# A change to a kernel

A Trainium2 kernel in raw Bass. Each change is traced through the code before it is run; then its result is given, and at the end why.

## The inputs

The reference program's inputs, by name, type and shape:

~~~text
x: float32 [2, 1024, 256]
ctx_1024: float32 [2, 154, 256]
fside_Bx16xSxS2_0: float32 [2, 16, 1024, 154]
mask_Bx16xSxS2_bk1: bool [2, 16, 1024, 154]
L0_attn_W_to: float32 [128, 256]
L0_attn_log_decay: float32 [64]
L0_attn_frequencies: float32 [64]
L0_attn_W_from: float32 [256, 128]
L0_attn_ln1_g: float32 [256]
L0_attn_ln1_b: float32 [256]
L0_attn_ln3_g: float32 [256]
L0_attn_ln3_b: float32 [256]
L0_attn_W_ffn1: float32 [1024, 256]
L0_attn_b_ffn1: float32 [1024]
L0_attn_W_ffn2: float32 [256, 1024]
L0_attn_b_ffn2: float32 [256]
L0_xattn_Wq: float32 [256, 256]
L0_xattn_bq: float32 [256]
L0_xattn_Wk: float32 [256, 256]
L0_xattn_bk: float32 [256]
L0_xattn_Wv: float32 [256, 256]
L0_xattn_bv: float32 [256]
L0_xattn_Wo: float32 [256, 256]
L0_xattn_bo: float32 [256]
L0_ffn_w1: float32 [1024, 256]
L0_ffn_conv_w: float32 [1024, 1, 3]
L0_ffn_conv_b: float32 [1024]
L0_ffn_w2: float32 [256, 1024]
L1_attn_Q: float32 [64, 256, 16]
L1_attn_K: float32 [64, 256, 16]
L1_attn_V: float32 [64, 256, 16]
L1_attn_W: float32 [256, 64, 16]
L1_xattn_q_weights: float32 [256, 16, 64]
L1_xattn_k_weights: float32 [256, 16, 64]
L1_xattn_v_weights: float32 [256, 16, 64]
L1_xattn_g_weights: float32 [256, 16, 64]
L1_xattn_g_bias: float32 [16, 64]
L1_xattn_o_weights: float32 [16, 64, 256]
L1_xattn_o_bias: float32 [256]
L1_ffn_w_gate: float32 [768, 256]
L1_ffn_w_up: float32 [768, 256]
L1_ffn_w_down: float32 [256, 768]
~~~

## The kernel

This version passes the check below. Parts that the changes do not touch are left out, as marked.

~~~python
from contextlib import ExitStack
import numpy as np
import concourse.bass as bass
from concourse import mybir
F32 = mybir.dt.float32
F32R = mybir.dt.float32r
BF16 = mybir.dt.bfloat16
U8 = mybir.dt.uint8
ALU = mybir.AluOpType
ACT = mybir.ActivationFunctionType
AX = mybir.AxisListType
P = 128
B, S, D = 2, 1024, 256
N = B * S
NT = N // P
BT = S // P
DC = D // P
S2 = 154
H = 16
F = 64
MAGIC = 12582912.0
# ... lines 22 to 32 left out
class Arrival:
    def __init__(self, group, count):
        self.sem, self.count = group.sem, count
class Stage:
    def __init__(self, prog, name, n=1, fence=True):
        self.prog, self.name, self.n, self.fence = prog, name, n, fence
        self.queue = {e: [] for e in ENGINES}
        self.signals = dict.fromkeys(ENGINES, 0)
        prog.stages.append(self)
        self.debug = {}
    def step(self, eng, fn, *waits, mark=None):
        self.queue[eng].append((waits, fn, None, mark))
        self.signals[eng] += 1
        return Token(self, eng, self.signals[eng])
    def join(self):
        for e in ENGINES:
            self.queue[e].append((dict(self.signals), None, None, "join"))
    def group(self, name):
        return Group(self.prog.sem(name), self)
    def dma(self, eng, group, fn, *waits):
        group.count += 1
        self.queue[eng].append((waits, fn, group, None))
    def pe(self, fn, *w):
        return self.step("pe", fn, *w)
    def act(self, fn, *w, mark=None):
        return self.step("act", fn, *w, mark=mark)
    def dve(self, fn, *w, mark=None):
        return self.step("dve", fn, *w, mark=mark)
    def pool(self, fn, *w):
        return self.step("pool", fn, *w)
# ... lines 63 to 86 left out
class Program:
    def __init__(self, nc, ctx):
        self.nc, self.ctx, self.stages, self.names = nc, ctx, [], 0
        self.progress = {e: self.sem("progress_" + e) for e in ENGINES}
        self.alone = {e: self.sem("alone_" + e) for e in ENGINES}
    def sem(self, name):
        self.names += 1
        return self.ctx.enter_context(self.nc.semaphore(f"{name}_{self.names}"))
# ... lines 95 to 107 left out
        before = None
# ... lines 109 to 121 left out
    def body(self, name, eng, s, i):
        waited = {}
# ... lines 124 to 131 left out
        for waits, fn, group, mark in s.queue[name]:
            if mark == "join":
                for other in ENGINES:
                    if waits[other]:
                        eng.wait_ge(self.progress[other], s.base[other] + i * s.signals[other] + waits[other])
# ... lines 137 to 141 left out
            for w in waits:
# ... lines 143 to 148 left out
                if isinstance(w, Group):
                    here = w.stage is s
                    value = 16 * w.count * ((i + 1) if here else w.stage.n)
                    if waited.get(id(w)):
# ... lines 153 to 160 left out
                if waited.get(key, -1) >= at:
# ... lines 162 to 177 left out
            else:
                last.then_inc(group.sem, 16)
def build(nc, a, out):
    ctx = ExitStack()
    with ctx:
        ctx.enter_context(nc.allow_non_contiguous_dma(reason="small vectors, read as columns"))
        pr = Program(nc, ctx)
        def sb(name, shape, dt=F32, scope=None):
            return (scope or ctx).enter_context(nc.sbuf_tensor(name, shape, dt))
        def rows(x, n=P):
            return bass.AP(x.tensor, x.offset, [[0, n], [1, x.shape[-1]]])
        def cols(t, start, n):
            return t[:, bass.ds(start, n)]
        PS = ctx.enter_context(nc.psum_tensor("PS", [P, 8, 512], F32))
        X = sb("X", [P, NT * D])
        XT = sb("XT", [P, DC, N])
        ident = sb("ident", [P, P])
        identb = sb("identb", [P, P], BF16)
        ones = sb("ones", [P, P])
        neghalf = sb("neghalf", [P, 1])
        LANES = 4
# ... lines 199 to 204 left out
        s0 = Stage(pr, "constants")
        g_x = s0.group("load_x")
        s0.dma("sp", g_x, lambda e, i: e.dma_start(X[:, :].rearrange("p (t d) -> p t d", d=D),
                                                   a["x"].rearrange("b (t p) d -> p (b t) d", p=P)))
        z = s0.pool(lambda e, i: e.memset(ident[:, :], 0.0))
        dg = s0.pool(lambda e, i: e.affine_select(out=ident[:, :], in_=ident[:, :], compare_op=ALU.not_equal, fill=1.0,
                                                  base=0, pattern=[[-1, P]], channel_multiplier=1), z)
        s0.pool(lambda e, i: e.memset(ones[:, :], 1.0))
# ... lines 213 to 219 stand in the diff
            last = None
            for n, k in enumerate(range(0, len(src), split)):
                bank = banks[n % len(banks)]
                part = src[k:k + split]
                ps = PS[:, bank, :] if dt == F32 else PS[:, bank, :].bitcast(BF16)
                width = int(np.prod(part[0].shape[1:]))
                def tr(e, i, part=part, ps=ps, width=width):
                    for q, x in enumerate(part):
                        m = e.transpose(ps[0:width, q * P:q * P + x.shape[0]], x, idn[0:x.shape[0], 0:x.shape[0]])
# ... lines 229 to 237 stand in the diff
            rl_, xl, s6, m2, rs = r4[:, lane, :], xs4[:, lane, :], st6[:, lane, :], mv[:, lane, :], rstd[:, lane, :]
            t = st.dve(lambda e, i: e.bn_stats(s6, rl_), t)
            yield True
            t = st.dve(lambda e, i: e.bn_aggr(m2, s6), t, mark="alone")
            yield True
            t = st.pool(lambda e, i: e.tensor_scalar(rs[:, 0:1], m2[:, 1:2], 1e-5, None, ALU.add), t)
            t = st.pool(lambda e, i: e.tensor_tensor(rs[:, 1:2], rs[:, 0:1], neghalf[:, :], ALU.pow), t)
            yield True
            return st.dve(lambda e, i: e.tensor_scalar(xl, rl_, m2[:, 0:1], rs[:, 1:2], ALU.subtract, ALU.mult), t, *waits)
        def turned(st, lane, t, *waits):
            def tr(e, i):
                for c in range(DC):
                    m = e.transpose(PS[:, 7 - lane, c * P:(c + 1) * P], xs4[:, lane, c * P:(c + 1) * P], ident[:, :])
                return m
            return st.pe(tr, t, *waits)
        def put(st, lane, t, tile):
            return st.act(lambda e, i: e.copy(XT[:, :, bass.ds(tile(i) * P, P)], PS[:, 7 - lane, 0:D].rearrange("p (c q) -> p c q", c=DC)), t, mark="alone")
        def norm(st, lane, t, tile, end=None):
            t = yield from scaled(st, lane, t)
            st.pool(lambda e, i: e.tensor_copy(cols(X, tile(i) * D, D), xs4[:, lane, :]), t)
            yield True
            t = turned(st, lane, t)
            yield True
            t = put(st, lane, t, tile)
# ... lines 262 to 267 stand in the diff
            W2T = sb("W2T", [P, 8, D], scope=sc)
            wtT = sb("wtT", [P, DC, P], scope=sc)
            wfT = sb("wfT", [P, D], scope=sc)
            vr = sb("vr", [P, S], scope=sc)
            vi = sb("vi", [P, S], scope=sc)
            lnc = sb("lnc", [P, 8], scope=sc)
# ... lines 274 to 319 stand in the diff
                t = turned(st, lane, t)
                yield True
                for c in range(DC):
                    ta = st.act(lambda e, i, c=c: e.activation(XT[:, c, bass.ds(tile(i) * P, P)], PS[:, 7 - lane, c * P:(c + 1) * P], ACT.Identity,
                                                          scale=lnc[:, g + c:g + c + 1], bias=lnc[:, g + 2 + c:g + 3 + c]), t)
                if end is not None:
                    end[lane] = ta
                yield True
            st = Stage(pr, "first norm", NT // LANES)
            def first_norm(st, lane):
                T = lambda i: i * LANES + lane
                t = st.dve(lambda e, i: e.tensor_copy(r4[:, lane, :], cols(X, T(i) * D, D)))
                yield from affine_flip(st, lane, t, T, 0)
            abreast(*[first_norm(st, lane) for lane in range(LANES)])
            st = Stage(pr, "spectral input")
            for k in range(2):
                def mm(e, i, k=k):
                    for b in range(B):
                        for part in range(2):
                            for c in range(DC):
                                m = e.matmul(PS[b * F:(b + 1) * F, 2 * part + k, :], wtT[:, c, part * F:(part + 1) * F],
# ... lines 341 to 389 left out
            def down(st, b, tile, made, added):
                at = lambda i: cols(X, (tile(i) + b * BT) * D, D)
                tx = st.pool(lambda e, i: e.tensor_tensor(at(i), at(i), b2s[:, :], ALU.add), added[b])
                def mm(e, i):
                    for k in range(8):
                        m = e.matmul(PS[:, b, 0:D], hT[:, k, b, :], W2T[:, k, :], start=k == 0, stop=k == 7)
# ... lines 396 to 398 left out
                t = st.dve(lambda e, i: e.scalar_tensor_tensor(r4[:, b, :], PS[:, b, 0:D], 0.1, at(i), ALU.mult, ALU.add), t, tx)
                yield True
                yield from norm(st, b, t, lambda i: tile(i) + b * BT)
            def network(st, tile):
                added, ends, free = {}, {}, [None] * 3
                yield from side_by_side(*[from_spectrum(st, b, tile, added, ends) for b in range(B)])
                for k in range(8):
                    def mm(e, i, k=k):
                        for c in range(DC):
                            x = XT[:, c, :].rearrange("p (b s) -> p b s", b=B)[:, :, bass.ds(tile(i) * P, P)]
                            m = e.matmul(PS[:, 2 + k % 3, 0:B * P].rearrange("p (b s) -> p b s", b=B), W1T[:, c, k * P:(k + 1) * P], x, start=c == 0, stop=c == DC - 1)
                        return m
                    t = st.pe(mm, free[k % 3], *ends.values())
                    free[k % 3] = st.act(lambda e, i, k=k: e.activation(hT[:, k, :, :].rearrange("p b q -> p (b q)"), PS[:, 2 + k % 3, 0:B * P], ACT.Gelu, bias=b1c[:, k:k + 1]), t)
# ... lines 413 to 419 stand in the diff
            for n, _ in enumerate(recurrence(st, lambda i: i + 1)):
                if n % 3 == 2:
                    next(rest, None)
            for _ in rest:
                pass
# ... lines 425 to 450 stand in the diff
            with ExitStack() as sc:
                kT = sb(name + "kT", [P, B, 2, S2], scope=sc)
                Kbds = [sb(f"{name}Kbd{b}", [P, M, hp * S2], scope=sc) for b in range(B)]
                Vms = [sb(f"{name}Vm{b}", [P, H, P], scope=sc) for b in range(B)]
                nvt = 4 if dv == 16 else 8
                Vts = [sb(f"{name}Vt{b}", [P, nvt, P], scope=sc) for b in range(B)]
                hm = sb(name + "hm", [P, hp], scope=sc)
                qT = sb(name + "qT", [P, M, P], scope=sc)
                sS = sb(name + "S", [P, H, S2], scope=sc)
                nm = sb(name + "nm", [P, H], scope=sc)
# ... lines 461 to 464 left out
                PT = sb(name + "PT", [P, 20, P], scope=sc)
# ... lines 466 to 468 left out
                if bias is not None:
                    bs = sb(name + "bs", [P, H, S2], scope=sc)
                    mk = sb(name + "mk", [P, H, S2], U8, scope=sc)
# ... lines 472 to 492 left out
                def values_of(st, b, used):
# ... lines 494 to 497 left out
                    for k in range(0, E, 512):
                        w = min(512, E)
                        bank = 4 + 2 * ((k // 512 + b) % 2)
                        def mv_(e, i, k=k, w=w, bank=bank):
                            for tail in range(2):
                                n = KT if tail else P
                                lo = b * S2 + tail * P
# ... lines 505 to 512 left out
                        for j in range(hp):
                            dst = Vm[:, h0 + j:h0 + nh:hp, j * dv:(j + 1) * dv]
                            src = PS[:, bank, 0:w].rearrange("p (m j v) -> p m j v", j=hp, v=dv)[:, :, j, :]
# ... lines 516 to 520 left out
                        for h in range(h0, h0 + nh):
                            blk = h // 4 if dv == 16 else h // hp
                            j = h % 4
                            dst = Vt[32 * j:32 * j + KT, blk, (h % hp) * dv:(h % hp + 1) * dv]
                            src = PS[0:KT, bank + 1, (h - h0) * dv:(h - h0 + 1) * dv]
# ... lines 526 to 538 left out
                def batch(b):
                    Kbd, Vm, Vt = Kbds[b], Vms[b], Vts[b]
                    def fetch(st, tile, group, *waits):
                        st.dma("sp", group, lambda e, i: e.dma_start(bs[:, :, :], bias[b, :, bass.ds(tile(i) * P, P), :].rearrange("h q k -> q h k")), *waits)
                        st.dma("sp", group, lambda e, i: e.dma_start(mk[:, :, :], mask[b, :, bass.ds(tile(i) * P, P), :].rearrange("h q k -> q h k")), *waits)
                    halves = range((M + 3) // 4)
                    def project(st, tile, W, dst, hf, bank, evac, *waits):
# ... lines 546 to 551 left out
                        t = st.pe(mm, *waits)
# ... lines 553 to 557 left out
                    def probabilities(st, tile, carry, ready=None, after=None):
                        tq, free, last = {}, [None] * 3, {}
# ... lines 560 to 566 left out
                        def scores(n, m, j, w):
                            bank = 1 + n % 3
                            h0 = m * hp + j
                            src = PS[:, bank, 0:w * S2]
# ... lines 571 to 574 left out
                                t = free[n % 3] = last["bias"] = st.dve(lambda e, i: e.tensor_tensor(own.rearrange("p h k -> p (h k)"), src, bb, ALU.add), t, ready)
# ... lines 576 to 605 left out
                    def result(st, tile, carry, before=None):
                        free, pts, tg, ty = {}, [], {}, []
# ... lines 608 to 610 left out
                        def turn(n):
# ... lines 612 to 620 left out
                            dst = PT[:, 4 * n:4 * n + 4, :].rearrange("p n q -> p (n q)")
# ... lines 622 to 626 left out
                        def values(hf):
# ... lines 628 to 642 left out
                            dst = yT[:, ms, :].rearrange("p m q -> p (m q)")
# ... lines 644 to 647 left out
                        def out_():
                            T = lambda i: tile(i) + b * BT
# ... lines 650 to 662 left out
                        if before:
                            scale, flipx = settle(st, before, carry)
# ... lines 665 to 667 left out
                    def settle(st, tile, carry):
                        T = lambda i: tile(i) + b * BT
                        def scale():
# ... lines 671 to 684 left out
                for b in range(B):
# ... lines 686 to 699 left out
                    else:
                        carry = {}
                        _, _, result0, settle0 = steps[b - 1]
# ... lines 703 to 705 left out
                    st = Stage(pr, name + " second tile")
                    carry = {}
                    weave(result(st, lambda i: 0, carry), probabilities(st, lambda i: 1, carry, at(lambda i: 4), more(st, lambda i: 2)), lead=2)
                    st = Stage(pr, name + " attention", BT - 3)
                    carry = {}
                    weave(result(st, lambda i: i + 1, carry, lambda i: i), probabilities(st, lambda i: i + 2, carry, at(lambda i: 2 * i + 6), more(st, lambda i: i + 3)), *pace)
                    st = Stage(pr, name + " last tiles")
                    carry = {}
                    weave(result(st, lambda i: BT - 2, carry, lambda i: BT - 3), probabilities(st, lambda i: BT - 1, carry, at(lambda i: 2 * BT)), lead=2)
                fetch, probabilities, result, settle = steps[B - 1]
                st = Stage(pr, name + " last tile")
                carry = {}
# ... lines 718 to 780 stand in the diff
                t3 = st.dve(lambda e, i: e.tensor_scalar(sc4[:, 3:4], sc4[:, 0:1], wcol, 1.0 / 127.0, ALU.mult, ALU.mult), t)
                return st.dve(lambda e, i: e.tensor_scalar(sc4[:, 2:3], sc4[:, 1:2], 127.0, None, ALU.mult), t2), t3
            def spread(st, t, col, bank):
                t = st.dve(lambda e, i: e.tensor_scalar(dqb[:, :], ones[:, :], col, None, ALU.mult), t)
                return st.pe(lambda e, i: e.matmul(PS[:, bank, 0:P], dqb[:, :], ident[:, :], start=True, stop=True), t)
            WIDE = 2
            am = sb("am", [P, WIDE], scope=sc)
# ... lines 788 to 792 left out
            def row_scale(st, t, lane, wcol):
# ... lines 794 to 796 left out
                t2 = st.dve(lambda e, i: e.reciprocal(sc4[:, 1:2], sc4[:, 0:1]), t)
                t3 = st.dve(lambda e, i: e.tensor_scalar(sc4[:, 3:4], sc4[:, 0:1], wcol, 1.0 / 127.0, ALU.mult, ALU.mult), t)
                yield True
                return st.dve(lambda e, i: e.tensor_scalar(sc4[:, 2:3], sc4[:, 1:2], 127.0, None, ALU.mult), t2), t3
# ... lines 801 to 806 left out
            def first_product(st, b, lane, held, q):
# ... lines 808 to 827 left out
                for hf in range(2):
                    bank = 2 * lane + hf
                    def mm(e, i, hf=hf, bank=bank):
                        for n in range(4):
                            k = hf * 4 + n
                            for c in range(DC):
                                m = e.matmul(PS[:, bank, n * P:(n + 1) * P], w1i[:, c, k * P:(k + 1) * P], xiT[:, lane, c, :], start=c == 0, stop=c == DC - 1)
# ... lines 835 to 837 left out
                    ends.append(st.dve(lambda e, i, hf=hf, bank=bank: e.tensor_tensor(hb[:, hf * 4:hf * 4 + 4, b, bass.ds(1 + tl(i) * P, P)], PS[:, bank, :].rearrange("p (k q) -> p k q", q=P),
                                                                                     bass.AP(rsb, lane * P, [[WIDE * P, P], [0, 4], [1, P]]), ALU.mult), t, tsb))
                held[lane] = tuple(ends)
                yield True
            for b in range(B):
                st = Stage(pr, "ternary first product", BT // (2 * WIDE))
                held = {}
                for q in range(0, 2 * WIDE, WIDE):
                    abreast(*[first_product(st, b, lane, held, q + lane) for lane in range(WIDE)])
            hs = sb("hs", [P, EC, 512], scope=sc)
            cv = sb("cv", [P, 4, 512], scope=sc)
            hq = sb("hq", [P, WIDE, EC, P], BF16, scope=sc)
# ... lines 850 to 858 stand in the diff
                free[k % 4] = st.act(lambda e, i: e.activation(hs[:, k, :], y, ACT.Silu), t)
                yield True
            def second_product(st, b, lane, q, start, ends):
                banks = slice(2 * lane, 2 * lane + 2)
                def tr(e, i):
                    for k in range(EC):
                        m = e.transpose(PS[:, 2 * lane + k // 4, (k % 4) * P:(k % 4 + 1) * P], hs[:, k, q * P:(q + 1) * P], ident[:, :])
# ... lines 866 to 868 left out
                t = st.dve(lambda e, i: e.tensor_reduce(am[:, lane:lane + 1], PS[:, banks, :], AX.XY, ALU.max, apply_absolute_value=True), t)
                yield True
                ts, td = yield from row_scale(st, t, lane, wsc[:, 3:4])
# ... lines 872 to 874 left out
                t = st.dve(lambda e, i: e.tensor_tensor(hm_[:, lane, :, :], hs[:, :, q * P:(q + 1) * P], bass.AP(rsb, lane * P, [[WIDE * P, P], [0, EC], [1, P]]), ALU.mult), t)
                yield True
                t = st.dve(lambda e, i: e.tensor_scalar(hq[:, lane, :, :], hm_[:, lane, :, :], MAGIC, MAGIC, ALU.add, ALU.subtract), t)
                yield True
                def mm(e, i):
                    for k in range(EC):
                        m = e.matmul(PS[:, 4 + lane, D:2 * D], hq[:, lane, k, :], w2i[:, k, :], start=k == 0, stop=k == EC - 1)
# ... lines 882 to 884 left out
                T = lambda i: i * 4 + q + b * BT
                t = st.dve(lambda e, i: e.scalar_tensor_tensor(r4[:, lane, :], PS[:, 4 + lane, D:2 * D], s4[:, lane, 3:4], cols(X, T(i) * D, D), ALU.mult, ALU.add), t)
                yield True
                yield from norm(st, lane, t, T, ends)
            def lane_of(st, b, lane, start):
                ends = {}
                for q in range(lane, 4, WIDE):
                    yield from second_product(st, b, lane, q, ends.get(lane, start), ends)
            for b in range(B):
                st = Stage(pr, "convolution", S // 512)
                free = {}
                for k in range(0, EC, 4):
                    abreast(*[convolve(st, b, k + n, free) for n in range(4)])
# ... lines 898 to 903 stand in the diff
            WzT = sb("WzT", [P, HP, D], scope=sc)
            def output(st, b, lane, ys):
                T = lambda i: i * LANES + lane + b * BT
                t = st.act(lambda e, i: e.copy(ys.rearrange("p (h q) -> p h q", h=HP), YT[:, :, bass.ds((i * LANES + lane) * P, P)]))
                yield True
                def mm(e, i):
                    for p in range(HP):
# ... lines 911 to 914 left out
                t = st.dve(lambda e, i: e.scalar_tensor_tensor(r4[:, lane, :], PS[:, lane, 0:D], 1.0 / 16, cols(X, T(i) * D, D), ALU.mult, ALU.add), t)
                yield True
                yield from norm(st, lane, t, T)
            with ExitStack() as inner:
                wqkv = [sb(f"w{k}T", [P, DC, H * 64], scope=inner) for k in "qkv"]
                with ExitStack() as lo:
                    raw = [sb(f"w{k}raw", [64, D * H], scope=lo) for k in "qkv"]
                    wz = sb("wz", [P, DC, 64 * H], scope=lo)
                    wzp = sb("wzp", [P, DC, 64 * H], scope=lo)
# ... lines 924 to 929 left out
                    def prep(k, c, hf, bank):
# ... lines 931 to 936 left out
                        dst = wqkv[k][:, c, hf * 512:(hf + 1) * 512]
# ... lines 938 to 973 left out
                def prepare(st, b, pair, u, carry):
                    free = {6: carry.get(6), 7: carry.get(7)}
                    read = carry.get("read" + u["name"])
# ... lines 977 to 979 left out
                    ready = []
# ... lines 981 to 983 left out
                    def weights():
                        for k in range(3):
                            tw.append(st.act(lambda e, i, k=k: e.copy(wp[:, k, :, :], wqkv[k][:, :, bass.ds(pair(i) * P, P)]), carry.get("projected")))
                    def project(k, blk):
# ... lines 988 to 997 left out
                        for h in range(2):
                            src = PS[h * 64:h * 64 + 64, bank, :]
# ... lines 1000 to 1043 left out
                def attend(st, b, pair, u, carry):
                    free = carry.setdefault("free", [None] * 4)
                    used = carry.setdefault("used", [[] for _ in range(6)])
                    ready = [carry.get("maxima"), carry.get("values")]
# ... lines 1048 to 1050 left out
                    def scores(qb, j, n):
                        c0 = max(0, (j - 4 * qb) * P)
                        q0, q1 = qb * 512 + c0, (qb + 1) * 512
                        for h in range(2):
# ... lines 1055 to 1066 left out
                            dst, src = sp_[:, qb, h, o], px[:, slot, o]
                            used[slot] = []
                        return [held[0], held[1]]
                    def add(qb, j, n, ts):
                        c0 = max(0, (j - 4 * qb) * P)
                        for h in range(2):
                            adder = (st.pool, st.dve)[h]
                            slot, before = 2 * (n % 3) + h, 2 * ((n - 1) % 3) + h
                            dst, src, one = sp_[:, qb, h, c0:512], px[:, slot, c0:512], px[:, before, c0:512]
# ... lines 1076 to 1098 left out
                    def turn(qb, j):
                        ts = scores(qb, j, state["n"])
                        if waiting:
                            add(*waiting[-1])
# ... lines 1103 to 1106 left out
                    def close(qb):
                        add(*waiting[-1])
                        while waiting:
                            ty = values(*waiting.pop(0), state["y"])
                        def mm(e, i):
                            for h in range(2):
                                m = e.matmul(PS[h * 64:(h + 1) * 64, 5, :], ones[:, 0:64], sp_[:, qb, h, :], start=True, stop=True)
                            return m
                        t = summed[qb] = st.pe(mm, sums[0], sums[1], carry.get("l"))
                        dst = lambda i: YT[:, bass.ds(pair(i), 1), qb * 512:(qb + 1) * 512].rearrange("p o q -> p (o q)")
                        carry["y"] = state["y"] = st.act(lambda e, i: e.copy(dst(i), PS[:, 4, :]), ty)
                        while carry["later"]:
                            carry["later"].pop(0)()
                        pieces = []
                        def invert(c):
                            pieces.append(st.dve(lambda e, i: e.reciprocal(rc[:, c * P:(c + 1) * P], PS[:, 5, c * P:(c + 1) * P]), t, carry.get("rc") if c == 0 else None))
                        def finish():
                            invert(3)
                            carry["l"] = pieces[-1]
                            carry["rc"] = st.pool(lambda e, i: e.tensor_tensor(dst(i), dst(i), rc, ALU.mult), pieces[-1], y)
                        y = state["y"]
                        carry["later"] += [lambda c=c: invert(c) for c in range(3)] + [finish]
                        carry["read" + u["name"]] = ty
                        carry["n"] = state["n"]
# ... lines 1131 to 1155 left out
        def cross_attention_1(sc):
# ... lines 1157 to 1159 left out
            bor = sb("x1bo", [P, D], scope=sc)
# ... lines 1161 to 1168 left out
            cross("x1", 64, lambda c, m: w["q"][:, c, m * P:(m + 1) * P], lambda c, m: w["k"][:, c, m * P:(m + 1) * P],
                  lambda c, k, n: w["v"][:, c, k:k + n], lambda m: wo[:, m, :], None, None, None, None, bor,
                  gate=(lambda c, m: w["g"][:, c, m * P:(m + 1) * P], gcol),
                  bias=a["fside_Bx16xSxS2_0"], mask=a["mask_Bx16xSxS2_bk1"], qscale=0.125, pace=(4, 2))
        with ExitStack() as sc:
            cross_attention_1(sc)
        IC = 6
        QMAX = 32767.0
        def swiglu_network(sc):
            wT = {k: sb(f"f{k}T", [P, DC, IC * P], scope=sc) for k in ("gate", "up")}
            wdT = sb("fdownT", [P, IC, D], scope=sc)
            with ExitStack() as lo:
                raw = {k: sb("f" + k, [P, IC * D], scope=lo) for k in ("gate", "up", "down")}
# ... lines 1182 to 1232 left out
            free = [None] * 4
            n = 0
            for s, k, dst in ((0, "up", U), (1, "gate", G)):
                for m in range(IC):
# ... lines 1237 to 1242 left out
                    ta = st.act(lambda e, i, m=m, dst=dst, bank=bank: e.copy(dst[:, m, bass.ds(i * 512, 512)], PS[:, bank, :]), t)
                    free[bank] = st.dve(lambda e, i, n=n, bank=bank: e.tensor_reduce(mx[:, n:n + 1], PS[:, bank, :], AX.X, ALU.max, apply_absolute_value=True), ta)
                    n += 1
                tm = st.dve(lambda e, i, s=s: e.tensor_reduce(mx[:, 12 + s:13 + s], mx[:, s * IC:(s + 1) * IC], AX.X, ALU.max), free[bank])
# ... lines 1247 to 1274 left out
            def down(st, lane):
                T = lambda i: i * LANES + lane
# ... lines 1277 to 1321 left out
~~~

## The check

Each version is built for the chip and then run in the instruction-level simulator with its race detector on. The run must end, and the outputs must be finite and agree with the reference within bounds. A version can fail by a data race, a semaphore race, a deadlock, NaN or inf, wrong values, a read of memory that it has not written, or a refusal by the build. The simulator fills memory that was never written with NaN and refuses most reads of bytes that still belong to an earlier tile.

## Change 1, to the kernel above

~~~diff
--- before.py
+++ after.py
@@ -213,7 +213,7 @@
         s0.pool(lambda e, i: e.memset(neghalf[:, :], -0.5))
         s0.dve(lambda e, i: e.tensor_copy(identb[:, :], ident[:, :]), dg)
         s0.dve(lambda e, i: e.tensor_copy(r, X[:, 0:D]), g_x)
-        def flip(st, src, dst, waits=(), banks=(6, 7), split=4):
+        def flip(st, src, dst, waits=(), banks=(6, 7), split=4, dve=True):
             dt = src[0].dtype
             idn = ident if dt == F32 else identb
             read = {}
@@ -229,9 +229,9 @@
                     return m
                 t = st.pe(tr, *waits, read.get(bank))
                 d = dst[n]
-                cp = (lambda e, i, d=d, ps=ps, m=len(part), w=width: e.copy(d, ps[0:w, 0:m * P])) if n % 2 else \
+                cp = (lambda e, i, d=d, ps=ps, m=len(part), w=width: e.copy(d, ps[0:w, 0:m * P])) if n % 2 or not dve else \
                      (lambda e, i, d=d, ps=ps, m=len(part), w=width: e.tensor_copy(d, ps[0:w, 0:m * P]))
-                read[bank] = st.act(cp, t) if n % 2 else st.dve(cp, t)
+                read[bank] = st.act(cp, t) if n % 2 or not dve else st.dve(cp, t)
                 last = (last or []) + [read[bank]]
             return last
         def scaled(st, lane, t, *waits):
@@ -262,6 +262,18 @@
             if end is not None:
                 end[lane] = t
             yield True
+        EC = 8
+        KT = S2 - P
+        ctxT = sb("ctxT", [P, DC, B * S2])
+        magic = sb("magic", [P, 2])
+        early = ctx.enter_context(ExitStack())
+        x0T = {k: sb("x0" + k + "T", [P, DC, D], scope=early) for k in ("Wq", "Wk", "Wv", "Wo")}
+        x0col = sb("x0col", [P, 6], scope=early)
+        x0bv = sb("x0bv", [P, D], scope=early)
+        x0bo = sb("x0bo", [P, D], scope=early)
+        w1i = sb("w1i", [P, DC, EC * P], BF16, scope=early)
+        w2i = sb("w2i", [P, EC, D], BF16, scope=early)
+        wsc = sb("wsc", [P, 8], scope=early)
         sc = ExitStack()
         with sc:
             W1T = sb("W1T", [P, DC, 4 * D], scope=sc)
@@ -274,46 +286,59 @@
             b1c = sb("b1c", [P, 8], scope=sc)
             b2r = sb("b2r", [P, D], scope=sc)
             par = sb("par", [P, 16], scope=sc)
-            lo = ExitStack()
-            with lo:
-                w1 = sb("w1", [P, 8, D], scope=lo)
-                w2 = sb("w2", [P, 2, 4 * D], scope=lo)
-                wt = sb("wt", [P, D], scope=lo)
-                wf = sb("wf", [P, 2, P], scope=lo)
-                st = Stage(pr, "spectral weights")
-                g = st.group("load_spectral")
-                st.dma("sp", g, lambda e, i: e.dma_start(wt[:, :], a["L0_attn_W_to"]))
-                st.dma("sp", g, lambda e, i: e.dma_start(wf[:, :, :], a["L0_attn_W_from"].rearrange("(c p) f -> p c f", p=P)))
-                st.dma("sp", g, lambda e, i: e.dma_start(w1[:, :, :], a["L0_attn_W_ffn1"].rearrange("(c p) d -> p c d", p=P)))
-                st.dma("sp", g, lambda e, i: e.dma_start(w2[:, :, :], a["L0_attn_W_ffn2"].rearrange("(c p) d -> p c d", p=P)))
-                st.dma("sp", g, lambda e, i: e.dma_start(b2r[:, :], rows(a["L0_attn_b_ffn2"])))
-                for k, nm in enumerate(("ln1_g", "ln1_b", "ln3_g", "ln3_b")):
-                    st.dma("act", g, lambda e, i, k=k, nm=nm: e.dma_start(
-                        lnc[:, 2 * k:2 * k + 2], a["L0_attn_" + nm].rearrange("(c p) -> p c", p=P)))
-                st.dma("act", g, lambda e, i: e.dma_start(b1c[:, :], a["L0_attn_b_ffn1"].rearrange("(c p) -> p c", p=P)))
-                for b in range(B):
-                    for k, nm in enumerate(("log_decay", "frequencies")):
-                        st.dma("act", g, lambda e, i, k=k, nm=nm, b=b: e.dma_start(
-                            par[b * F:(b + 1) * F, k:k + 1], a["L0_attn_" + nm].rearrange("(f o) -> f o", o=1)))
-                flip(st, [wt[:, 0:P], wt[:, P:D]], [wtT[:, :, :].rearrange("p c f -> p (c f)")], (g,))
-                flip(st, [wf[:, c, :] for c in range(2)], [wfT[:, :]], (g,), banks=(5,))
-                flip(st, [w1[:, c, d * P:(d + 1) * P] for d in range(DC) for c in range(8)],
-                     [W1T[:, d, k * 512:(k + 1) * 512] for d in range(DC) for k in range(2)], (g,), banks=(3, 4))
-                flip(st, [w2[:, c, k * P:(k + 1) * P] for k in range(8) for c in range(2)],
-                     [W2T[:, k:k + 2, :].rearrange("p k d -> p (k d)") for k in range(0, 8, 2)], (g,), banks=(1, 2))
-                t = st.act(lambda e, i: e.activation(par[:, 2:3], par[:, 0:1], ACT.Sigmoid), g)
-                t = st.act(lambda e, i: e.activation(par[:, 3:4], par[:, 1:2], ACT.Tanh), g)
-                t = st.dve(lambda e, i: e.tensor_scalar(par[:, 13:14], par[:, 3:4], 0.1, None, ALU.mult), t)
-                t = st.dve(lambda e, i: e.tensor_scalar(par[:, 14:15], par[:, 13:14], float(np.pi / 2), None, ALU.add), t)
-                t = st.act(lambda e, i: e.activation(par[:, 4:5], par[:, 13:14], ACT.Sin), t)
-                t = st.act(lambda e, i: e.activation(par[:, 5:6], par[:, 14:15], ACT.Sin), t)
-                t = st.dve(lambda e, i: e.reciprocal(par[:, 6:7], par[:, 5:6]), t)
-                t = st.dve(lambda e, i: e.tensor_tensor(par[:, 7:8], par[:, 4:5], par[:, 6:7], ALU.mult), t)
-                st.dve(lambda e, i: e.tensor_tensor(par[:, 8:9], par[:, 2:3], par[:, 5:6], ALU.mult))
-                st.dve(lambda e, i: e.tensor_scalar(par[:, 9:10], par[:, 5:6], 0.1, None, ALU.mult))
-                st.dve(lambda e, i: e.tensor_scalar(par[:, 10:11], par[:, 4:5], -0.1, None, ALU.mult))
-                st.dve(lambda e, i: e.tensor_scalar(par[:, 11:12], par[:, 4:5], 0.1, None, ALU.mult))
-                st.dve(lambda e, i: e.tensor_scalar(par[:, 12:13], par[:, 7:8], -1.0, None, ALU.mult), t)
+            w1 = sb("w1", [P, 8, D], scope=sc)
+            w2 = sb("w2", [P, 2, 4 * D], scope=sc)
+            wt = sb("wt", [P, D], scope=sc)
+            wf = sb("wf", [P, 2, P], scope=sc)
+            cm = sb("cm", [P, B, D], scope=sc)
+            ct = sb("ct", [P, B, D], scope=sc)
+            x0raw = {k: sb("x0" + k, [P, DC, D], scope=sc) for k in x0T}
+            wr = [sb("t1", [P, EC * D], scope=sc), sb("t2", [P, DC * EC * P], scope=sc)]
+            wi = [sb("t1i", [P, EC * D], BF16, scope=sc), sb("t2i", [P, DC * EC * P], BF16, scope=sc)]
+            wj = sb("wj", [P, EC * D], scope=sc)
+            st = Stage(pr, "spectral weights")
+            g = st.group("load_spectral")
+            st.dma("sp", g, lambda e, i: e.dma_start(wt[:, :], a["L0_attn_W_to"]))
+            st.dma("sp", g, lambda e, i: e.dma_start(wf[:, :, :], a["L0_attn_W_from"].rearrange("(c p) f -> p c f", p=P)))
+            g_ffn, g_ctx, g_x0, g_tern = (st.group("load_" + k) for k in ("gelu", "context", "cross0", "ternary"))
+            st.dma("sp", g_ffn, lambda e, i: e.dma_start(w1[:, :, :], a["L0_attn_W_ffn1"].rearrange("(c p) d -> p c d", p=P)))
+            st.dma("sp", g_ffn, lambda e, i: e.dma_start(w2[:, :, :], a["L0_attn_W_ffn2"].rearrange("(c p) d -> p c d", p=P)))
+            st.dma("sp", g_ctx, lambda e, i: e.dma_start(cm[:, :, :], a["ctx_1024"][:, 0:P, :].rearrange("b k d -> k b d")))
+            st.dma("sp", g_ctx, lambda e, i: e.dma_start(ct[0:KT, :, :], a["ctx_1024"][:, P:S2, :].rearrange("b k d -> k b d")))
+            for k in x0T:
+                st.dma("sp", g_x0, lambda e, i, k=k: e.dma_start(x0raw[k][:, :, :], a["L0_xattn_" + k].rearrange("(c p) d -> p c d", p=P)))
+            st.dma("sp", g_tern, lambda e, i: e.dma_start(wr[0][:, :].rearrange("p (c d) -> p c d", c=EC), a["L0_ffn_w1"].rearrange("(c p) d -> p c d", p=P)))
+            st.dma("sp", g_tern, lambda e, i: e.dma_start(wr[1][:, :].rearrange("p (c d) -> p c d", c=DC), a["L0_ffn_w2"].rearrange("(c p) d -> p c d", p=P)))
+            st.dma("act", g, lambda e, i: e.dma_start(b2r[:, :], rows(a["L0_attn_b_ffn2"])))
+            for k, nm in enumerate(("ln1_g", "ln1_b", "ln3_g", "ln3_b")):
+                st.dma("act", g, lambda e, i, k=k, nm=nm: e.dma_start(
+                    lnc[:, 2 * k:2 * k + 2], a["L0_attn_" + nm].rearrange("(c p) -> p c", p=P)))
+            st.dma("act", g, lambda e, i: e.dma_start(b1c[:, :], a["L0_attn_b_ffn1"].rearrange("(c p) -> p c", p=P)))
+            for b in range(B):
+                for k, nm in enumerate(("log_decay", "frequencies")):
+                    st.dma("act", g, lambda e, i, k=k, nm=nm, b=b: e.dma_start(
+                        par[b * F:(b + 1) * F, k:k + 1], a["L0_attn_" + nm].rearrange("(f o) -> f o", o=1)))
+            st.dma("act", g_x0, lambda e, i: e.dma_start(x0bv[:, :], rows(a["L0_xattn_bv"])))
+            st.dma("act", g_x0, lambda e, i: e.dma_start(x0bo[:, :], rows(a["L0_xattn_bo"])))
+            st.dma("act", g_x0, lambda e, i: e.dma_start(x0col[:, 0:2], a["L0_xattn_bq"].rearrange("(c p) -> p c", p=P)))
+            st.dma("act", g_x0, lambda e, i: e.dma_start(x0col[:, 2:4], a["L0_xattn_bk"].rearrange("(c p) -> p c", p=P)))
+            flip(st, [wt[:, 0:P], wt[:, P:D]], [wtT[:, :, :].rearrange("p c f -> p (c f)")], (g,))
+            flip(st, [wf[:, c, :] for c in range(2)], [wfT[:, :]], (g,), banks=(5,))
+            st.dve(lambda e, i: e.memset(magic[:, 0:1], MAGIC))
+            st.dve(lambda e, i: e.memset(magic[:, 1:2], -MAGIC))
+            t = st.act(lambda e, i: e.activation(par[:, 2:3], par[:, 0:1], ACT.Sigmoid), g)
+            t = st.act(lambda e, i: e.activation(par[:, 3:4], par[:, 1:2], ACT.Tanh), g)
+            t = st.dve(lambda e, i: e.tensor_scalar(par[:, 13:14], par[:, 3:4], 0.1, None, ALU.mult), t)
+            t = st.dve(lambda e, i: e.tensor_scalar(par[:, 14:15], par[:, 13:14], float(np.pi / 2), None, ALU.add), t)
+            t = st.act(lambda e, i: e.activation(par[:, 4:5], par[:, 13:14], ACT.Sin), t)
+            t = st.act(lambda e, i: e.activation(par[:, 5:6], par[:, 14:15], ACT.Sin), t)
+            t = st.dve(lambda e, i: e.reciprocal(par[:, 6:7], par[:, 5:6]), t)
+            t = st.dve(lambda e, i: e.tensor_tensor(par[:, 7:8], par[:, 4:5], par[:, 6:7], ALU.mult), t)
+            st.dve(lambda e, i: e.tensor_tensor(par[:, 8:9], par[:, 2:3], par[:, 5:6], ALU.mult))
+            st.dve(lambda e, i: e.tensor_scalar(par[:, 9:10], par[:, 5:6], 0.1, None, ALU.mult))
+            st.dve(lambda e, i: e.tensor_scalar(par[:, 10:11], par[:, 4:5], -0.1, None, ALU.mult))
+            st.dve(lambda e, i: e.tensor_scalar(par[:, 11:12], par[:, 4:5], 0.1, None, ALU.mult))
+            st.dve(lambda e, i: e.tensor_scalar(par[:, 12:13], par[:, 7:8], -1.0, None, ALU.mult), t)
             def affine_flip(st, lane, t, tile, g, end=None):
                 t = yield from scaled(st, lane, t)
                 yield True
@@ -413,7 +438,52 @@
                     yield True
                 yield from side_by_side(*[down(st, b, tile, free, added) for b in range(B)])
             st = Stage(pr, "recurrence, first chunk")
+            def beside(st):
+                flip(st, [w1[:, c, d * P:(d + 1) * P] for d in range(DC) for c in range(8)],
+                     [W1T[:, d, k * 512:(k + 1) * 512] for d in range(DC) for k in range(2)], (g_ffn,), banks=(3, 4), dve=False)
+                flip(st, [w2[:, c, k * P:(k + 1) * P] for k in range(8) for c in range(2)],
+                     [W2T[:, k:k + 2, :].rearrange("p k d -> p (k d)") for k in range(0, 8, 2)], (g_ffn,), banks=(1, 2), dve=False)
+                t = None
+                for n in range(2):
+                    t = st.act(lambda e, i, n=n: e.activation(wj[:, :], wr[n][:, :], ACT.Abs, accum_out=wsc[:, n:n + 1]), g_tern, t)
+                tm = st.pe(lambda e, i: e.matmul(PS[:, 0, 0:2], ones[:, :], wsc[:, 0:2], start=True, stop=True), t)
+                flip(st, [cm[:, b, c * P:(c + 1) * P] for b in range(B) for c in range(DC)],
+                     [ctxT[:, :, b * S2:b * S2 + P] for b in range(B)], (g_ctx,), banks=(6, 7), split=2, dve=False)
+                def tails(e, i):
+                    for b in range(B):
+                        for c in range(DC):
+                            m = e.transpose(PS[:, 5, (b * DC + c) * 32:(b * DC + c) * 32 + KT], ct[0:KT, b, c * P:(c + 1) * P], ident[0:KT, 0:KT])
+                    return m
+                t = st.pe(tails, g_ctx)
+                for b in range(B):
+                    t5 = st.act(lambda e, i, b=b: e.copy(ctxT[:, :, b * S2 + P:(b + 1) * S2],
+                                                         PS[:, 5, b * 64:b * 64 + 64].rearrange("p (c k) -> p c k", c=DC)[:, :, 0:KT]), t)
+                st.act(lambda e, i: e.mul(x0col[:, 4:6], x0col[:, 0:2], 0.25), g_x0)
+                for _ in range(30):
+                    yield True
+                t = st.dve(lambda e, i: e.tensor_scalar(wsc[:, 2:4], PS[:, 0, 0:2], 1.0 / (D * EC * P), 1e-5, ALU.mult, ALU.max), tm)
+                yield True
+                t = st.dve(lambda e, i: e.reciprocal(wsc[:, 4:6], wsc[:, 2:4]), t)
+                ready = {}
+                for n in range(2):
+                    ta = st.act(lambda e, i, n=n: e.activation(wr[n][:, :], wr[n][:, :], ACT.Identity, scale=wsc[:, 4 + n:5 + n], bias=magic[:, 0:1]), t)
+                    ready[n] = st.pool(lambda e, i, n=n: e.tensor_scalar(wr[n][:, :], wr[n][:, :], MAGIC + 1, MAGIC - 1, ALU.min, ALU.max), ta)
+                for k in x0T:
+                    t5 = flip(st, [x0raw[k][:, c, d * P:(d + 1) * P] for d in range(DC) for c in range(DC)],
+                              [x0T[k][:, d, :] for d in range(DC)], (g_x0, t5) if not isinstance(t5, list) else (g_x0, *t5), banks=(5, 6), split=2, dve=False)
+                for n in range(2):
+                    ready[n] = st.act(lambda e, i, n=n: e.activation(wi[n][:, :], wr[n][:, :], ACT.Identity, bias=magic[:, 1:2]), ready[n])
+                v = wi[0][:, :].rearrange("p (c d) -> p c d", c=EC)
+                t1 = flip(st, [v[:, c, d * P:(d + 1) * P] for d in range(DC) for c in range(EC)],
+                          [w1i[:, d, k * 512:(k + 1) * 512] for d in range(DC) for k in range(2)], (ready[0], *t5), banks=(6, 7), dve=False)
+                v = wi[1][:, :].rearrange("p (c d) -> p c d", c=DC)
+                flip(st, [v[:, c, k * P:(k + 1) * P] for k in range(EC) for c in range(DC)],
+                     [w2i[:, k:k + 2, :].rearrange("p k d -> p (k d)") for k in range(0, EC, 2)], (ready[1], *t1), banks=(6, 7), dve=False)
+                yield True
+            rest = beside(st)
             for _ in recurrence(st, lambda i: 0):
+                next(rest, None)
+            for _ in rest:
                 pass
             st = Stage(pr, "recurrence and network", S // C - 1)
             rest = network(st, lambda i: i)
@@ -425,26 +495,6 @@
             st = Stage(pr, "network, last tiles")
             for _ in network(st, lambda i: BT - 1):
                 pass
-        KT = S2 - P
-        ctxT = sb("ctxT", [P, DC, B * S2])
-        with ExitStack() as lo:
-            cm = sb("cm", [P, B, D], scope=lo)
-            ct = sb("ct", [P, B, D], scope=lo)
-            st = Stage(pr, "context")
-            g = st.group("load_context")
-            st.dma("sp", g, lambda e, i: e.dma_start(cm[:, :, :], a["ctx_1024"][:, 0:P, :].rearrange("b k d -> k b d")))
-            st.dma("sp", g, lambda e, i: e.dma_start(ct[0:KT, :, :], a["ctx_1024"][:, P:S2, :].rearrange("b k d -> k b d")))
-            flip(st, [cm[:, b, c * P:(c + 1) * P] for b in range(B) for c in range(DC)],
-                 [ctxT[:, :, b * S2:b * S2 + P] for b in range(B)], (g,), banks=(6, 7), split=2)
-            def tails(e, i):
-                for b in range(B):
-                    for c in range(DC):
-                        m = e.transpose(PS[:, 5, (b * DC + c) * 32:(b * DC + c) * 32 + KT], ct[0:KT, b, c * P:(c + 1) * P], ident[0:KT, 0:KT])
-                return m
-            t = st.pe(tails, g)
-            for b in range(B):
-                st.dve(lambda e, i, b=b: e.tensor_copy(ctxT[:, :, b * S2 + P:(b + 1) * S2],
-                                                       PS[:, 5, b * 64:b * 64 + 64].rearrange("p (c k) -> p c k", c=DC)[:, :, 0:KT]), t)
         def cross(name, dv, WQ, WK, WV, WO, load, qcol, kcol, vrow, orow, gate=None, bias=None, mask=None, qscale=1.0, pace=(2, 2)):
             hp = P // dv
             M = H // hp
@@ -718,63 +768,18 @@
                 for step in result(st, lambda i: BT - 1, carry, lambda i: BT - 2) + list(settle(st, lambda i: BT - 1, carry)):
                     step()
         def cross_attention_0(sc):
-            wT = {k: sb("x0" + k + "T", [P, DC, D], scope=sc) for k in ("Wq", "Wk", "Wv", "Wo")}
-            raw = {k: sb("x0" + k, [P, DC, D], scope=sc) for k in ("Wq", "Wk", "Wv", "Wo")}
-            colv = sb("x0col", [P, 6], scope=sc)
-            bvr = sb("x0bv", [P, D], scope=sc)
-            bor = sb("x0bo", [P, D], scope=sc)
-            st = Stage(pr, "cross attention 0 weights")
-            g = st.group("load_cross0")
-            for k in raw:
-                st.dma("sp", g, lambda e, i, k=k: e.dma_start(raw[k][:, :, :], a["L0_xattn_" + k].rearrange("(c p) d -> p c d", p=P)))
-            st.dma("act", g, lambda e, i: e.dma_start(bvr[:, :], rows(a["L0_xattn_bv"])))
-            st.dma("act", g, lambda e, i: e.dma_start(bor[:, :], rows(a["L0_xattn_bo"])))
-            st.dma("act", g, lambda e, i: e.dma_start(colv[:, 0:2], a["L0_xattn_bq"].rearrange("(c p) -> p c", p=P)))
-            st.dma("act", g, lambda e, i: e.dma_start(colv[:, 2:4], a["L0_xattn_bk"].rearrange("(c p) -> p c", p=P)))
-            for n, k in enumerate(raw):
-                flip(st, [raw[k][:, c, d * P:(d + 1) * P] for d in range(DC) for c in range(DC)],
-                     [wT[k][:, d, :] for d in range(DC)], (g,), banks=(2 * n, 2 * n + 1), split=2)
-            st.dve(lambda e, i: e.tensor_scalar(colv[:, 4:6], colv[:, 0:2], 0.25, None, ALU.mult), g)
-            cross("x0", 16, lambda c, m: wT["Wq"][:, c, m * P:(m + 1) * P], lambda c, m: wT["Wk"][:, c, m * P:(m + 1) * P],
-                  lambda c, k, w: wT["Wv"][:, c, :], lambda m: wT["Wo"][:, m, :], None, colv[:, 4:6], colv[:, 2:4], bvr, bor, qscale=0.25)
+            cross("x0", 16, lambda c, m: x0T["Wq"][:, c, m * P:(m + 1) * P], lambda c, m: x0T["Wk"][:, c, m * P:(m + 1) * P],
+                  lambda c, k, w: x0T["Wv"][:, c, :], lambda m: x0T["Wo"][:, m, :], None, x0col[:, 4:6], x0col[:, 2:4], x0bv, x0bo, qscale=0.25)
         with ExitStack() as sc:
             cross_attention_0(sc)
-        EC = 8
         def ternary_network(sc):
-            w1i = sb("w1i", [P, DC, EC * P], BF16, scope=sc)
-            w2i = sb("w2i", [P, EC, D], BF16, scope=sc)
             hb = sb("hb", [P, EC, B, S + 2], scope=sc)
             cw = sb("cw", [P, EC, 4], scope=sc)
-            wsc = sb("wsc", [P, 8], scope=sc)
-            with ExitStack() as lo:
-                wr = [sb("t1", [P, EC * D], scope=lo), sb("t2", [P, DC * EC * P], scope=lo)]
-                wi = [sb("t1i", [P, EC * D], BF16, scope=lo), sb("t2i", [P, DC * EC * P], BF16, scope=lo)]
-                wj = sb("wj", [P, EC * D], scope=lo)
-                st = Stage(pr, "ternary weights")
-                g = st.group("load_ternary")
-                st.dma("sp", g, lambda e, i: e.dma_start(wr[0][:, :].rearrange("p (c d) -> p c d", c=EC), a["L0_ffn_w1"].rearrange("(c p) d -> p c d", p=P)))
-                st.dma("sp", g, lambda e, i: e.dma_start(wr[1][:, :].rearrange("p (c d) -> p c d", c=DC), a["L0_ffn_w2"].rearrange("(c p) d -> p c d", p=P)))
-                st.dma("act", g, lambda e, i: e.dma_start(cw[:, :, 0:3], a["L0_ffn_conv_w"].rearrange("(c p) o k -> p c (o k)", p=P)))
-                st.dma("act", g, lambda e, i: e.dma_start(cw[:, :, 3], a["L0_ffn_conv_b"].rearrange("(c p) -> p c", p=P)))
-                st.pool(lambda e, i: e.memset(hb[:, :, :, 0:S + 2:S + 1], 0.0))
-                prev = None
-                for n in range(2):
-                    t = st.act(lambda e, i, n=n: e.activation(wj[:, :], wr[n][:, :], ACT.Abs, accum_out=wsc[:, n:n + 1]), g, prev)
-                    t = st.pe(lambda e, i, n=n: e.matmul(PS[:, n, 0:1], ones[:, :], wsc[:, n:n + 1], start=True, stop=True), t)
-                    t = st.dve(lambda e, i, n=n: e.tensor_scalar(wsc[:, 2 + n:3 + n], PS[:, n, 0:1], 1.0 / (D * EC * P), 1e-5, ALU.mult, ALU.max), t)
-                    t = st.dve(lambda e, i, n=n: e.reciprocal(wsc[:, 4 + n:5 + n], wsc[:, 2 + n:3 + n]), t)
-                    t = st.dve(lambda e, i, n=n: e.tensor_scalar(wj[:, :], wr[n][:, :], wsc[:, 4 + n:5 + n], MAGIC, ALU.mult, ALU.add), t)
-                    t = st.dve(lambda e, i, n=n: e.tensor_scalar(wj[:, :], wj[:, :], MAGIC + 1, MAGIC - 1, ALU.min, ALU.max), t)
-                    prev = t = st.dve(lambda e, i, n=n: e.tensor_scalar(wi[n][:, :], wj[:, :], MAGIC, None, ALU.subtract), t)
-                    v = wi[n][:, :]
-                    if n == 0:
-                        v = v.rearrange("p (c d) -> p c d", c=EC)
-                        flip(st, [v[:, c, d * P:(d + 1) * P] for d in range(DC) for c in range(EC)],
-                             [w1i[:, d, k * 512:(k + 1) * 512] for d in range(DC) for k in range(2)], (t,), banks=(4, 5))
-                    else:
-                        v = v.rearrange("p (c d) -> p c d", c=DC)
-                        flip(st, [v[:, c, k * P:(k + 1) * P] for k in range(EC) for c in range(DC)],
-                             [w2i[:, k:k + 2, :].rearrange("p k d -> p (k d)") for k in range(0, EC, 2)], (t,), banks=(6, 7))
+            st = Stage(pr, "convolution's taps")
+            g_taps = st.group("load_taps")
+            st.dma("act", g_taps, lambda e, i: e.dma_start(cw[:, :, 0:3], a["L0_ffn_conv_w"].rearrange("(c p) o k -> p c (o k)", p=P)))
+            st.dma("act", g_taps, lambda e, i: e.dma_start(cw[:, :, 3], a["L0_ffn_conv_b"].rearrange("(c p) -> p c", p=P)))
+            st.pool(lambda e, i: e.memset(hb[:, :, :, 0:S + 2:S + 1], 0.0))
             def row_scale(st, t, sc4, amax, wcol, bank, fill):
                 t = st.dve(lambda e, i: e.tensor_scalar(sc4[:, 0:1], amax, 1e-5, None, ALU.max), t)
                 t2 = st.dve(lambda e, i: e.reciprocal(sc4[:, 1:2], sc4[:, 0:1]), t)
@@ -850,9 +855,9 @@
             hm_ = sb("hm_", [P, WIDE, EC, P], scope=sc)
             def convolve(st, b, k, free):
                 y = cv[:, k % 4, :]
-                t = st.act(lambda e, i: e.activation(y, hb[:, k, b, bass.ds(1 + i * 512, 512)], ACT.Identity, scale=cw[:, k, 1:2], bias=cw[:, k, 3:4]), free.get(k % 4))
-                yield True
-                t = st.dve(lambda e, i: e.scalar_tensor_tensor(y, hb[:, k, b, bass.ds(i * 512, 512)], cw[:, k, 0:1], y, ALU.mult, ALU.add), t)
+                t = st.act(lambda e, i: e.activation(y, hb[:, k, b, bass.ds(1 + i * 512, 512)], ACT.Identity, scale=cw[:, k, 1:2], bias=cw[:, k, 3:4]), free.get(k % 4), g_taps)
+                yield True
+                t = st.dve(lambda e, i: e.scalar_tensor_tensor(y, hb[:, k, b, bass.ds(i * 512, 512)], cw[:, k, 0:1], y, ALU.mult, ALU.add), t, g_taps)
                 yield True
                 t = st.dve(lambda e, i: e.scalar_tensor_tensor(y, hb[:, k, b, bass.ds(2 + i * 512, 512)], cw[:, k, 2:3], y, ALU.mult, ALU.add), t)
                 yield True
@@ -898,6 +903,7 @@
                 abreast(*[lane_of(st, b, lane, free[3]) for lane in range(WIDE)])
         with ExitStack() as sc:
             ternary_network(sc)
+        early.close()
         HP = H // 2
         def causal_attention(sc):
             YT = sb("YT", [P, HP, S], scope=sc)
~~~

### Trace

**1. Hunks, in order.**
- `flip` gains `dve=True`; with False every evacuation is `e.copy` on ACT.
- `EC`, `KT`, `ctxT`, `magic` and an `early` stack (`x0T`, `x0col`, `x0bv`, `x0bo`, `w1i`, `w2i`, `wsc`) come before `sc`.
- The `lo` scope goes. `w1`, `w2`, `wt`, `wf`, `cm`, `ct`, `x0raw`, `wr`, `wi`, `wj` live in `sc`. Groups are `g`, `g_ffn`, `g_ctx`, `g_x0`, `g_tern`.
- - `beside(st)` enters "recurrence, first chunk", using banks 0 to 7 on PE, ACT and DVE, and Pool for steps in SBUF only.
- The stages for context, cross-attention 0 weights and ternary weights go; "convolution's taps" with `g_taps` arrives.
- `convolve` waits `g_taps`; `early.close()` follows the ternary network.

**2. SBUF bytes.** X and XT are 16,384 each; r4 and xs4, by their indexing, 4,096 each; constants about 1.3 KiB: near 41.5 KiB. `early` holds 8,192 + 1,024 + 1,024 + 4,096 + 4,096 and crumbs, 18 KiB; `ctxT` 2,464. The older `sc` tiles printed (W1T, W2T, wtT, wfT, vr, vi, b2r) come to about 27 KiB. The tiles kept longer are w1 and w2 16 KiB, wt and wf 2, cm and ct 4, x0raw 8, wr 16, wi 8, wj 8: 62 KiB. That is about 151 KiB. Left-out lines allocate hT (8 KiB by its indices), b2s and the recurrence's buffers. The Trainium skill's SBUF page gives about 208 KiB usable, so nearly 48 KiB remain after hT and b2s. The exact total cannot be formed, but nothing printed comes near the limit.

**3. Does a wait on a group from another stage ask for the right count?** `value = 16 * w.count * ((i + 1) if here else w.stage.n)`. The stage has n = 1. `g_ffn` counts 2, so 32. `g_ctx` 32, `g_tern` 32. `g_x0` has four SP and four ACT loads: 128. Each is the full sum of that group's semaphore, so every transfer has landed, in line with the Trainium skill's DMA page, where only the full count means landed data. `g_taps` asks 32. Mixing SP and ACT in one group changes nothing at a full-sum wait.

**4. First writers of the new names.** `x0bv`, `x0bo` and `x0col[:, 0:4]` belong to `g_x0`. ACT waits it before `e.mul(x0col[:, 4:6], ...)`, PE before the x0 flips. Later readers on DVE or Pool come in later stages, ordered by the fence between stages whose lines are left out; the same fence between stages covers W1T and wtT. `magic` is written by two DVE memsets in "spectral weights" and read by ACT two or more stages later. `b2r` moves from the SP to the ACT queue but keeps group `g`. All have a writer.

**5. `beside`, first part.** The w1 flip has 16 pieces and split 4: trips n = 0..3 on banks 3, 4, 3, 4. Trip 2 waits `read.get(3)`, the ACT copy of trip 0. The w2 flip does the same on 1, 2. Were these banks still read by "spectral input", which writes banks `2 * part + k` = 0..3? Its results go into another stage; the evacuation is in left-out lines, while `vr` and `vi` span all S columns. Nothing printed reads those banks later.

Abs n=0 waits `g_tern`, writes `wj` and `wsc[:, 0:1]`; n=1 also waits the first token, closing the write over `wj`. `tm` waits the second token and reads both columns. Its output is bank 0, columns 0:2, alone in that bank within `beside`.

**6. Context and banks 5 to 7.** The cm flip: four pieces, split 2, bank 6 for b=0 and 7 for b=1, each evacuated by ACT into `[P, 2, 128]`. `tails` writes bank 5 at offsets 0, 32, 64, 96, 26 wide; ACT copies `[P, 2, 26]` for each b, `t5` being the last. Next the Wq flip uses banks 5 and 6. Its bank 6 has no dictionary entry from the cm flip, and cm's return value is dropped. Is that a collision of PE against an ACT read? PE waits `t5`, a later ACT step than both cm copies; the Trainium skill calls the ACT queue strict FIFO, and progress counts one per step, so reaching `t5` requires the increments of the earlier copies. The bank is free. The other keys wait `(g_x0, *t5)`, where the list holds both banks' copies.

**7. Ternary weights.** DVE computes `wsc[:, 2:4]` from bank 0 after `tm`, then the reciprocal into 4:6 after `t`. ACT rewrites `wr[n]` in place with scale `wsc[:, 4 + n]` and bias MAGIC, waiting that reciprocal, which lies behind both Abs reads through `tm`. Pool clamps `wr[n]` to MAGIC ± 1 after `ta`; its operands are SBUF only, legal for GpSimd. ACT then writes bf16 `wi[n]` with bias −MAGIC after `ready[n]`.

Are the values the old ones? Before, DVE did mult, add, min, max, subtract. The ScalarE page says the affine is one fused multiply-add with a single rounding, so only a product within rounding error of a half-integer could differ. The clamp stays before the subtraction; MAGIC ± 1 are exact and the result is −1, 0 or 1. `wsc[:, 3:4]` keeps its meaning for `second_product`.

**8. Last flips.** w1i waits `(ready[0], *t5)` on banks 6, 7. Bank 7 was last read by cm's b=1 copy, an ACT step before the x0 copies; bank 6 by an x0 copy in `t5`. w2i waits `(ready[1], *t1)`, and `t1` lists every evacuation of banks 6 and 7. The source dtype is bf16, so `identb` and the bitcast bank are chosen, four 128-wide blocks inside 1,024 bf16 columns. The ACT copy from bf16 PSUM to bf16 SBUF is a legal read.

**9. Can the interleaving stop?** Every wait names a token already created, so queue order is topological on all engines: DVE's `t` waits `tm`, PE's `tm` waits ACT, ACT's Abs waits DMA. The 30 yields only space instructions out, and `for _ in rest` drains the remainder. Whether `recurrence` touches PSUM is in left-out lines; it later runs interleaved with `network`, which itself occupies banks 0 to 4, 6 and 7. No conflict shows.

**10. Removed blocks and taps.** `cross_attention_0` now reads only `early` tiles and `ctxT`, finished stages earlier. The taps stage keeps the `hb` border memset. `cw` is first read by `convolve` on ACT, which waits `g_taps`, and by the first DVE step, which waits it too; the third operation follows that token on DVE.

`early.close()` frees tiles whose last readers are ternary stages. No printed `ctx`-level tile is allocated between, so the release nests. Semaphores grow by two groups net.

**11. Weighing.** No printed access lacks an order or a writer. The riskiest new access is the x0 flip's write to bank 6 with cm's tokens dropped; `(g_x0, t5)` closes it by ACT order. What remains is hidden: the recurrence's buffers and banks, and the fence. The forecast is a pass.

Verdict before the run: it passes the check (chance of passing: 80 in 100).

### Result

The version passed the check.

## Why change 1 passed

A near version failed with a data race:

~~~text
RaceCondition: Single-core race (core 0)
READ(cw) without proper synchronization with prior op WRITE(cw) that updates load_taps_17 to 32, but this READ only waited on load_taps_17 >= 0. The prior op is SDMA packets on HWDGE queue of Activation (qActDynamicHW) engines 0,1,2,3,4,5,6,7,8,9,10,11,12,13,14,15 (#15 on engine 0).
Prior Instruction I-6395 : ACT DMACopy out=[dt.float32@cw_set+3:[[32, 128], [4, 8], [1, 1]]] in=[dt.float32@in_L0_ffn_conv_b_set:[[1, 128], [128, 8], [1, 1]]] queue=qActDynamicHW mode=Copy oob_is_err=True cce_op=AluOpType.bypass single_packet=False ant_dge_precooked=True  update:S[load_taps_17]+=16
[cut]
~~~

From that version to this one:

~~~diff
--- before.py
+++ after.py
@@ -777,7 +777,7 @@
             cw = sb("cw", [P, EC, 4], scope=sc)
             st = Stage(pr, "convolution's taps")
-            g = st.group("load_taps")
-            st.dma("act", g, lambda e, i: e.dma_start(cw[:, :, 0:3], a["L0_ffn_conv_w"].rearrange("(c p) o k -> p c (o k)", p=P)))
-            st.dma("act", g, lambda e, i: e.dma_start(cw[:, :, 3], a["L0_ffn_conv_b"].rearrange("(c p) -> p c", p=P)))
+            g_taps = st.group("load_taps")
+            st.dma("act", g_taps, lambda e, i: e.dma_start(cw[:, :, 0:3], a["L0_ffn_conv_w"].rearrange("(c p) o k -> p c (o k)", p=P)))
+            st.dma("act", g_taps, lambda e, i: e.dma_start(cw[:, :, 3], a["L0_ffn_conv_b"].rearrange("(c p) -> p c", p=P)))
             st.pool(lambda e, i: e.memset(hb[:, :, :, 0:S + 2:S + 1], 0.0))
             def row_scale(st, t, sc4, amax, wcol, bank, fill):
@@ -856,7 +856,7 @@
             def convolve(st, b, k, free):
                 y = cv[:, k % 4, :]
-                t = st.act(lambda e, i: e.activation(y, hb[:, k, b, bass.ds(1 + i * 512, 512)], ACT.Identity, scale=cw[:, k, 1:2], bias=cw[:, k, 3:4]), free.get(k % 4))
-                yield True
-                t = st.dve(lambda e, i: e.scalar_tensor_tensor(y, hb[:, k, b, bass.ds(i * 512, 512)], cw[:, k, 0:1], y, ALU.mult, ALU.add), t)
+                t = st.act(lambda e, i: e.activation(y, hb[:, k, b, bass.ds(1 + i * 512, 512)], ACT.Identity, scale=cw[:, k, 1:2], bias=cw[:, k, 3:4]), free.get(k % 4), g_taps)
+                yield True
+                t = st.dve(lambda e, i: e.scalar_tensor_tensor(y, hb[:, k, b, bass.ds(i * 512, 512)], cw[:, k, 0:1], y, ALU.mult, ALU.add), t, g_taps)
                 yield True
                 t = st.dve(lambda e, i: e.scalar_tensor_tensor(y, hb[:, k, b, bass.ds(2 + i * 512, 512)], cw[:, k, 2:3], y, ALU.mult, ALU.add), t)
~~~

The place that could most easily break is `cw`. In the passing kernel its two loads shared group `g` with the two ternary weight loads, and the Abs activation waited on `g`, so a full count of 64 covered them before any later stage read the taps. The change moves that activation into `beside` under `g_tern`. The taps stay behind in a stage whose printed body holds no waiter, only two loads and a memset.

`g_taps` in `convolve` keeps it right. The activation that reads `cw[:, k, 1:2]` and `cw[:, k, 3:4]` waits on it, and so does the first DVE step. The wait asks 16 * 2 = 32. The second DVE step follows that step's token.

The near version differs only there: its group is `g`, and `convolve` has no wait on it. The message names the pair's writer, the ACT-queue load of column 3, and says the READ "only waited on load_taps_17 >= 0". The reader is cut. It is likely the activation, whose bias is column 3. So the boundary between stages did not stand in for the group wait.

The deciding rule comes from the message and from the DMA page of the Trainium skill: only the full semaphore count means the data has landed.

The trace in hindsight. The deciding step is 10, with the count in step 3: the first two `convolve` steps that read `cw` wait on `g_taps`, 32, and the third follows the second's token. Recounting the rest holds: 62 KiB of longer-lived tiles, 128 for `g_x0`, four trips on banks 3, 4, 3, 4, two groups net.

Step 10 has two false phrases. The first is that `cross_attention_0` "now reads only `early` tiles and `ctxT`". It calls `cross`, which also reads `PS` and its own tiles; `ctxT` is read in lines left out. The second is that `early.close()` frees tiles "whose last readers are ternary stages": that holds for `w1i`, `w2i` and `wsc`, but the `x0` tiles are last passed to `cross` in `cross_attention_0`, which is earlier still, so the release stays safe.

Steps 4, 5 and 9 rested on left-out lines: the fence, the spectral evacuation and the recurrence's banks. The pass settles these in the simulator only; a chip was not run. Step 11 ranks bank 6 as the riskiest access; the near run failed at `cw`.

To carry over. When a weight-preparation block moves to an earlier stage and leaves some loads of its old DMA group behind, check that the first reader of those loads waits on their group at its full count, or is ordered after a step that does, since the moved instruction may have held the only wait.
